# A change to a kernel

A Trainium2 kernel in Tile. Each change is traced through the code before it is run; then its result is given, and at the end why.

## The inputs

From the reference program:

~~~python
kernel_name = 'mk_seq_preln_d1_jaxref_r4_56402a'
_drawn_inputs = setup_inputs
def setup_inputs(seed: int=0):
    np.random.seed(seed)
    _w = jnp.asarray
    def _L0_attn_setup():
        import jax, jax.numpy as jnp
        import numpy as np
        EMBED_DIM = 512
        NUM_HEADS = 32
        HEAD_DIM = EMBED_DIM // NUM_HEADS
        BATCH = 2
        SEQ_LEN = 512
        key = jax.random.key(seed)
        ks = jax.random.split(key, 5)
        scale = 1.0 / np.sqrt(EMBED_DIM)
        x = jax.random.normal(ks[0], (BATCH, SEQ_LEN, EMBED_DIM), dtype=jnp.float32)
        Wq = jax.random.normal(ks[1], (EMBED_DIM, EMBED_DIM), dtype=jnp.float32) * scale
        Wk = jax.random.normal(ks[2], (EMBED_DIM, EMBED_DIM), dtype=jnp.float32) * scale
        Wv = jax.random.normal(ks[3], (EMBED_DIM, EMBED_DIM), dtype=jnp.float32) * scale
        Wo = jax.random.normal(ks[4], (EMBED_DIM, EMBED_DIM), dtype=jnp.float32) * scale
        return {'x': x, 'Wq': Wq, 'Wk': Wk, 'Wv': Wv, 'Wo': Wo}
    _L0_attn_in = _L0_attn_setup()
    def _L0_ffn_setup():
        import jax, jax.numpy as jnp
        import numpy as np
        HIDDEN = 512
        INTER = 1376
        LUT_SIZE = 16
        def _ghost_linear(x, idx, lut):
            w = lut[idx]
            return jnp.einsum('bsh,oh->bso', x, w)
        key = jax.random.key(seed)
        k_x, k_lut, k_g, k_u, k_d = jax.random.split(key, 5)
        x = jax.random.normal(k_x, (2, 1024, HIDDEN), dtype=jnp.float32)
        lut = jax.random.normal(k_lut, (LUT_SIZE,), dtype=jnp.float32) * 0.02
        gate_idx = jax.random.randint(k_g, (INTER, HIDDEN), 0, LUT_SIZE, dtype=jnp.int32)
        up_idx = jax.random.randint(k_u, (INTER, HIDDEN), 0, LUT_SIZE, dtype=jnp.int32)
        down_idx = jax.random.randint(k_d, (HIDDEN, INTER), 0, LUT_SIZE, dtype=jnp.int32)
        return {'x': x, 'lut': lut, 'gate_idx': gate_idx, 'up_idx': up_idx, 'down_idx': down_idx}
    _L0_ffn_in = _L0_ffn_setup()
    _d = {'L0_attn_x': _L0_attn_in['x'], 'L0_attn_Wq': _L0_attn_in['Wq'], 'L0_attn_Wk': _L0_attn_in['Wk'], 'L0_attn_Wv': _L0_attn_in['Wv'], 'L0_attn_Wo': _L0_attn_in['Wo'], 'L0_ffn_lut': _L0_ffn_in['lut'], 'L0_ffn_gate_idx': _L0_ffn_in['gate_idx'], 'L0_ffn_up_idx': _L0_ffn_in['up_idx'], 'L0_ffn_down_idx': _L0_ffn_in['down_idx']}
    _x0 = _d['L0_attn_x']
    _d['L0_attn_x'] = jax.random.normal(jax.random.fold_in(jax.random.key(seed), 1), (2, 2048, 512), dtype=_x0.dtype)
    del _x0
    return _d
def setup_inputs(seed=0):
    import zlib
    import numpy as np
    out = dict(_drawn_inputs(seed))
    spreads = {}
    factors = {}
    for name, (base, spread) in spreads.items():
        noise = np.random.default_rng([zlib.crc32(name.encode()), seed]).standard_normal(out[name].shape)
        drawn = base * np.exp(spread * noise) if base else spread * noise
        out[name] = jnp.asarray(drawn.astype(out[name].dtype))
    for name, factor in factors.items():
        out[name] = (out[name] * factor).astype(out[name].dtype)
    return out
~~~

## The kernel

This version passes the check below. Parts that the changes do not touch are left out, as marked.

~~~python
from contextlib import ExitStack
import concourse.bass as bass
import concourse.tile as tile
from concourse import mybir
from concourse._compat import with_exitstack
from concourse.masks import make_identity
F32 = mybir.dt.float32
BF16 = mybir.dt.bfloat16
I32 = mybir.dt.int32
I16 = mybir.dt.int16
AF = mybir.ActivationFunctionType
ALU = mybir.AluOpType
AX = mybir.AxisListType
ENG = mybir.EngineType
PSUM = bass.MemoryType.PSUM
DRAM = bass.MemoryType.DRAM
P = 128
H = 256
EPS = 1e-5
QK_SCALE = 0.25
@with_exitstack
def tile_attn_ffn(
# ... lines 23 to 34 left out
):
    nc = tc.nc
    B, S, E = x.shape
    KB = E // P
    NLUT = lut.shape[1]
    INTER = down_idx.shape[0]
    J = 4
    CH = J * P
    NCH = B * S // CH
    CPB = S // CH
    NBLK = NCH * J
    NPR = NCH // 2
    FT = [(f, min(P, INTER - f)) for f in range(0, INTER, P)]
    NFT = len(FT)
    NPAIR = NFT // 2
    assert E == 512 and NLUT == 16 and S % CH == 0 and NFT == 2 * NPAIR + 1
    assert B == 2 and NCH == 8
    Q = 32
# ... lines 53 to 56 left out
    )
    const = ctx.enter_context(tc.tile_pool(name="const", bufs=1))
    small = ctx.enter_context(tc.tile_pool(name="small", bufs=3))
    wdp = ctx.enter_context(tc.tile_pool(name="wdp", bufs=1))
    dram = ctx.enter_context(tc.tile_pool(name="dram", bufs=1, space=DRAM))
    ident = const.tile([P, P], F32, tag="ident", name="ident")
    lut_sb = const.tile([P, NLUT], F32, tag="lut", name="lut_sb")
    lut_x = const.tile([P, NLUT // 2], I32, tag="lutx", name="lut_x")
    eps_sb = const.tile([P, 1], F32, tag="eps", name="eps_sb")
    lut_i = lut_sb.bitcast(I32)
    wd = wdp.tile([P, NFT, E], F32, tag="wd", name="wd")
    nd = dram.tile([NCH, P, KB, J, P], F32, tag="nd", name="nd")
    xnd = dram.tile([NCH, P, KB, J, P], F32, tag="xnd", name="xnd")
    hd = dram.tile([NCH, NFT, P, CH], F32, tag="hd", name="hd")
    keep = tc.alloc_tile_pool(name="keep", bufs=1)
    def room(tag, name):
        return keep.tile([P, J, E], F32, tag=tag, name=name)
    wgu = tc.alloc_tile_pool(name="wgu", bufs=1)
    sums = tc.alloc_tile_pool(name="sums", bufs=10)
    gub = tc.alloc_tile_pool(name="gub", bufs=1, side="right")
    xnp = tc.alloc_tile_pool(name="xnp", bufs=1, side="right")
    def sub(dest, a, b):
        nc.vector.tensor_tensor(dest, a, b, ALU.subtract)
    def add(dest, a, b):
        nc.vector.tensor_tensor(dest, a, b, ALU.add)
    class Norm:
        def __init__(self, c, name, back=None):
            self.name, self.back = f"{name}{c}", back
            if back:
                self.std, self.mean = back.rstd, back.nmr
            self.rstd = const.tile([P, J], F32, tag=f"rstd_{self.name}", name=f"rstd_{self.name}")
            self.nmr = const.tile([P, J], F32, tag=f"nmr_{self.name}", name=f"nmr_{self.name}")
            self.minus, self.scale = -1.0, 1.0
        def stats(self, j, block):
            if j == 0:
                self.mv = small.tile([P, J, 2], F32, tag="mv", name=f"mv_{self.name}")
                self.r0 = small.tile([P, J], F32, tag="r0", name=f"r0_{self.name}")
                self.q = small.tile([P, J], F32, tag="q", name=f"q_{self.name}")
            st = small.tile([P, 6], F32, tag="st", name=f"st_{self.name}_{j}")
            nc.vector.bn_stats(st, block)
            nc.vector.bn_aggr(self.mv[:, j, :], st)
        def sums(self, j, total, block):
            if j == 0:
                self.mv = small.tile([P, J, 2], F32, tag="mv", name=f"mv_{self.name}")
                self.r0 = small.tile([P, J], F32, tag="r0", name=f"r0_{self.name}")
                self.q = small.tile([P, J], F32, tag="q", name=f"q_{self.name}")
            mean, var = self.mv[:, j, 0:1], self.mv[:, j, 1:2]
            junk = xnp.tile([P, E], BF16, tag="junk", name=f"junk_{self.name}_{j}", bufs=1)
            nc.scalar.mul(mean, total, -1.0 / E)
            nc.scalar.activation(junk, block, AF.Square, bias=mean, accum_out=var)
            self.minus, self.scale = 1.0, 1.0 / E
        def sqrt(self, a, b):
            nc.scalar.activation(self.r0[:, a:b], self.mv[:, a:b, 1], AF.Sqrt, bias=eps_sb, scale=self.scale)
        def first(self, block):
            self.xn = xnp.tile([P, KB, 2, P], F32, tag="xn", name=f"xn_{self.name}_0", bufs=2)
            x = block.rearrange("p (i e) -> p i e", i=KB)
            half = KB // 2
            self.rest(0, 1, lambda: nc.vector.tensor_scalar(
                self.xn[:, half:, 0, :], x[:, half:, :], self.mv[:, 0, 0:1], self.rstd[:, 0:1],
                ALU.subtract, ALU.mult,
            ))
            nc.scalar.activation(
                self.xn[:, :half, 0, :], x[:, :half, :], AF.Identity,
                bias=self.nmr[:, 0:1], scale=self.rstd[:, 0:1],
            )
        def rest(self, a, b, between=lambda: None):
            r0, q = self.r0[:, a:b], self.q[:, a:b]
            mean, var = self.mv[:, a:b, 0], self.mv[:, a:b, 1]
            rstd, nmr = self.rstd[:, a:b], self.nmr[:, a:b]
            stt = nc.vector.scalar_tensor_tensor
            nc.vector.reciprocal(r0, r0)
            if self.scale != 1.0:
                nc.vector.tensor_scalar_mul(var, var, self.scale)
            stt(q, var, EPS, r0, ALU.add, ALU.mult)
            stt(q, q, -0.5, r0, ALU.mult, ALU.mult)
            stt(rstd, q, 1.5, r0, ALU.add, ALU.mult)
            between()
            stt(nmr, mean, self.minus, rstd, ALU.mult, ALU.mult)
            if self.back:
                nc.vector.reciprocal(self.std[:, a:b], rstd)
                nc.vector.tensor_scalar_mul(self.mean[:, a:b], mean, -self.minus)
        def pair(self, j, block, quarters=False):
            if j % 2 == 0:
                self.xn = xnp.tile([P, KB, 2, P], F32, tag="xn", name=f"xn_{self.name}_{j}", bufs=2)
            to = self.xn[:, :, j % 2, :]
            if quarters:
                to = to.rearrange("p i (m a) -> p m i a", a=Q)
                block = block.rearrange("p (m i a) -> p m i a", i=KB, a=Q)
            else:
                block = block.rearrange("p (i e) -> p i e", i=KB)
            self.normed(j, block, to)
            return self.xn
        def store(self, j, dest):
            if j % 2:
                nc.scalar.dma_start(dest[:, :, j - 1 : j + 1, :], self.xn)
        def undone(self, j, xn, to):
            nc.scalar.activation(
                to.rearrange("p (m i a) -> p i m a", i=KB, a=Q),
                xn.rearrange("p i (m a) -> p i m a", a=Q), AF.Identity,
                bias=self.mean[:, j : j + 1], scale=self.std[:, j : j + 1],
            )
        def normed(self, j, block, to):
            nc.scalar.activation(
                to, block, AF.Identity, bias=self.nmr[:, j : j + 1],
                scale=self.rstd[:, j : j + 1],
            )
    class Job:
        def __init__(self, name, rows, cols, load, dest, after, gate):
            self.name, self.rows, self.cols = name, rows, cols
            self.load, self.dest, self.after, self.gate = load, dest, after, gate
        def fetch(self, queue=nc.gpsimd):
            self.idx = gub.tile([P, 512], I32, tag="idx", name=f"idx_{self.name}", bufs=2)[
                : self.rows, : self.cols
            ]
            self.load(queue, self.idx)
        def cast(self):
            self.b3 = self.bits("b3", 2)
            nc.scalar.copy(self.b3, self.idx)
        def bits(self, tag, bufs):
            t = gub.tile([P, 512], I16, tag=tag, name=f"{tag}_{self.name}", bufs=bufs)
            return t[: self.rows, : self.cols]
        def ops(self):
            rows, f, idx, b3 = self.rows, self.cols / 1024, self.idx, self.b3
            vec = nc.vector
            w = self.dest()
            b1, b2 = self.bits("b1", 1), self.bits("b2", 1)
            vec.tensor_scalar(b1, b3, 2, None, ALU.bitwise_and)
            vec.tensor_scalar(b2, b3, 4, None, ALU.bitwise_and)
            yield 0.2 + 0.54 * f
            vec.tensor_scalar(idx, idx, 31, 31, ALU.logical_shift_left, ALU.arith_shift_right)
            yield 0.1 + 0.55 * f
            vec.tensor_scalar(b3, b3, 8, None, ALU.bitwise_and)
            yield 0.1 + 0.27 * f
            masks = [None, b1, b2, b3]
            def pick(level, at, dest):
                if level == 1:
                    k = at // 2
                    vec.tensor_scalar(
                        dest.bitcast(I32), idx, lut_x[:rows, k : k + 1],
                        lut_i[:rows, at : at + 1], ALU.bitwise_and, ALU.bitwise_xor,
                    )
                    yield 0.2 + 0.55 * f
                    return
                yield from pick(level - 1, at, dest)
                half = 1 << (level - 1)
                t = gub.tile(
                    [P, 512], F32, tag="pick", name=f"{self.name}_{level}_{at}", bufs=3
                )[:rows, : self.cols]
                yield from pick(level - 1, at + half, t)
                vec.copy_predicated(dest, masks[level - 1], t)
                yield 0.1 + 1.17 * f
            yield from pick(4, 0, w)
            yield from self.after()
    gw, gu = {}, {}
    l2a, l2b = {}, {}
    passed = [0]
    def gate_job(f):
        f0, rows = FT[f]
        n = KB * rows
        def load(queue, idx):
            queue.dma_start(idx, gate_idx[:, KB * f0 : KB * f0 + n])
        def dest():
            t = wgu.tile([P, KB, P], F32, tag="wg", name=f"wg_{f}", bufs=3)
            gw[f] = t.rearrange("p k r -> p (k r)")[:, :n]
            return gw[f]
        def after():
            gw[f] = gw[f].rearrange("p (k r) -> p k r", k=KB)
            if f % 2 and f > 1:
                t = wgu.tile([P, 4, P], F32, tag="l", name=f"l_{f}", bufs=1)
                a11, a12 = gw[f - 1][:, 2, :], gw[f - 1][:, 3, :]
                a21, a22 = gw[f][:, 2, :], gw[f][:, 3, :]
                s1, s2, s3, s4 = (t[:, q, :] for q in range(4))
                for op, d, u, v in (
                    (add, s1, a21, a22), (sub, s2, s1, a11), (sub, s3, a11, a21), (sub, s4, a12, s2)
                ):
                    op(d, u, v)
                    yield 0.25
                l2a[f // 2] = {"22": a22, "S1": s1, "S2": s2, "S3": s3, "S4": s4}
        return Job(f"g{f}", P, n, load, dest, after, lambda: f < 3 + passed[0])
    def up_job(f):
        f0, rows = FT[f]
        n = KB * rows
        up = []
        def load(queue, idx):
            queue.dma_start(idx, up_idx[:, KB * f0 : KB * f0 + n])
        def dest():
            t = wgu.tile([P, KB, P], F32, tag="wu", name=f"wu_{f}", bufs=2)
            up.append(t.rearrange("p k r -> p (k r)")[:, :n])
            return up[0]
        def after():
            g, u = gw[f], up[0].rearrange("p (k r) -> p k r", k=KB)
            t = wgu.tile([P, 3, 2, P], F32, tag="s", name=f"s_{f}", bufs=2)
            a11, a12, a21, a22 = g[:, 0:2, :], g[:, 2:4, :], u[:, 0:2, :], u[:, 2:4, :]
            s1, s2, s4 = (t[:, q, :, :rows] for q in range(3))
            for op, d, v, w in (
                (add, s1, a21, a22), (sub, s2, s1, a11), (sub, a21, a11, a21), (sub, s4, a12, s2)
            ):
                op(d, v, w)
                yield 0.42
            gu[f] = {"11": a11, "12": a12, "S3": a21, "22": a22, "S1": s1, "S2": s2, "S4": s4}
            if f == NFT - 1:
                t = wgu.tile([P, 4, P], F32, tag="l", name=f"l_{f}", bufs=1)
                both, minus = t[:, 0, :rows], t[:, 1, :rows]
                add(both, a12[:, 0, :], a12[:, 1, :])
                nc.vector.tensor_scalar_mul(minus, a12[:, 0, :], -1.0)
                yield 0.42
                gu[f]["both"], gu[f]["minus"] = both, minus
        return Job(f"u{f}", P, n, load, dest, after, lambda: f < 2 + passed[0])
    def down_job(i):
        f0, rows = FT[i]
        return Job(
            f"wd{i}", rows, E, lambda queue, idx: queue.dma_start(idx, down_idx[f0 : f0 + rows, :]),
            lambda: wd[:rows, i, :], lambda: iter(()), lambda: True,
        )
    jobs = [job(f) for f in range(2) for job in (gate_job, up_job)]
    jobs += [down_job(i) for i in range(6)]
    for f in range(2, NFT - 1, 2):
        jobs += [gate_job(f), up_job(f), gate_job(f + 1), up_job(f + 1), down_job(5 + f // 2)]
    jobs += [gate_job(NFT - 1), up_job(NFT - 1), down_job(NFT - 1)]
    assert len(jobs) == 3 * NFT
    def looked_up():
        for i, job in enumerate(jobs):
            while not job.gate():
                yield None
            if i == 0:
                job.cast()
            for k, cost in enumerate(job.ops()):
                yield cost
                if k == 9 and i + 1 < len(jobs):
                    jobs[i + 1].cast()
            if i + 2 < len(jobs):
                jobs[i + 2].fetch()
    lookup = looked_up()
    owed = [0.0]
    def pump(us):
        owed[0] = min(owed[0] + us, 2 * us + 1.0)
        while owed[0] > 0:
            cost = next(lookup, None)
            if cost is None:
                return
            owed[0] -= cost
# ... lines 298 to 300 left out
    nc.sync.dma_start(xc[1], xr[1])
    nc.sync.dma_start(lut_sb, lut.to_broadcast([P, NLUT]))
    for c in range(2, 4):
        nc.sync.dma_start(xc[c], xr[c])
    jobs[0].fetch(nc.sync)
    for c in range(4, NCH):
        nc.sync.dma_start(xc[c], xr[c])
    jobs[1].fetch(nc.sync)
    def load_weight(src, tag, name):
        t = room(tag, name)
        nc.sync.dma_start(t, src.rearrange("(k p) f -> p k f", p=P))
        return t
    nc.gpsimd.memset(eps_sb, EPS)
    make_identity(nc, ident)
    nc.scalar.activation(small.tile([P, 1], F32, tag="warm", name="warm"), eps_sb, AF.Sqrt)
    pps = tc.alloc_tile_pool(name="pps", bufs=1, space=PSUM)
    def bank(name):
        return pps.tile([P, E], F32, tag="ps", name=name, bufs=8)
    idle = bank("idle")
    for i in range(3):
        nc.tensor.matmul(
            idle.rearrange("p (k r) -> p k r", k=KB), ident,
            ident.unsqueeze(1).to_broadcast([P, KB, P]), start=True, stop=True,
        )
    ln1 = [Norm(c, "a") for c in range(NCH)]
    ln2 = [Norm(c, "f", back=ln1[c]) for c in range(NCH)]
    gp = {}
    STORED = 3
# ... lines 329 to 341 left out
    class Operand(dict):
        def __init__(self, name, todo):
            self.name, self.todo = name, [lambda op=op: op() for op in todo]
        def new(self, tag):
            self[tag] = sums.tile([P, 2, H], F32, tag="e", name=f"{tag}_{self.name}")
            return self[tag]
    def left(t, name, order=("S2", "S4", "S1")):
        a11, a21 = t[:, 0:2, :H], t[:, 0:2, H:]
        a12, a22 = t[:, 2:4, :H], t[:, 2:4, H:]
        def s3():
            for tag in order:
                o.new(tag)
            sub(a21, a11, a21)
            o.update({"11": a11, "12": a12, "22": a22, "S3": a21})
# ... lines 356 to 363 left out
        def t3():
            for tag in order:
                o.new(tag)
            sub(b12, b22, b12)
            o.update({"11": b11, "21": b21, "22": b22, "T3": b12})
# ... lines 369 to 374 left out
    def gram_out(b):
        gs[b] = room(f"sq{b}", f"g_{b}")
        for i in range(KB):
            nc.scalar.copy(gs[b][:, i, i * P :], gp[b][i][:, i * P :])
    def gram_mirror(b):
        g, copies = gs[b], []
        for m in range(1, KB):
            ps = bank(f"gt_{b}_{m}")
            for i in range(m):
                nc.tensor.transpose(
                    ps[:, i * P : (i + 1) * P], g[:, i, m * P : (m + 1) * P], ident
                )
            copies.append(lambda d=g[:, m, : m * P], u=ps[:, : m * P]: nc.scalar.copy(d, u))
        return copies
    def stats1(c, *js):
        for j in js:
            ln1[c].stats(j, xc[c][:, j, :])
# ... lines 392 to 405 left out
    def second(a):
        stats1(1, a, a + 1)
        ln1[1].sqrt(a, a + 2)
        ln1[1].rest(a, a + 2)
    second(0)
    lut_pairs = lut_i.rearrange("p (k two) -> p k two", two=2)
    ahead = []
    to_store = [divmod(k, J) for k in range(STORED * J)]
    def n_stored():
        c, j = to_store.pop(0)
        t = sums.tile([P, E], F32, tag="e", name=f"n_{c}_{j}")
        ln1[c].normed(j, xc[c][:, j, :], t)
        nc.scalar.dma_start(nd[c][:, :, j, :], t.rearrange("p (i e) -> p i e", i=KB))
    for c in range(1, NCH):
        for j in range(J):
# ... lines 421 to 433 left out
            elif ahead and c > STORED + 2:
                for op in ahead[:4]:
                    op()
                del ahead[:4]
            else:
                pump(1.9)
            if c == 1 and j == 1:
                nc.vector.tensor_tensor(
                    lut_x, lut_pairs[:, :, 0], lut_pairs[:, :, 1], ALU.bitwise_xor
                )
            if c == CPB and j == 1:
                gram_out(0)
            if c == CPB + 1 and j == 3:
                wk_sb = load_weight(wk, "a0", "wk_sb")
                wq_sb = load_weight(wq, "a1", "wq_sb")
                wk_ops = right(wk_sb, "wk")
                ahead += wk_ops.todo
            if c == CPB and j == 3:
                copies = gram_mirror(0)
            if c == CPB + 1 and j == 1:
                for copy in copies:
                    copy()
                g_ops = [left(gs[0], "g_0")]
                ahead += g_ops[0].todo
    class Square:
        def __init__(self, a, b, dest, name):
            self.a, self.b, self.name = a, b, name
            self.c11, self.c12 = dest[:, 0:2, :H], dest[:, 0:2, H:]
            self.c21, self.c22 = dest[:, 2:4, :H], dest[:, 2:4, H:]
        def mm(self, ps, a, b, first):
            for m in range(2):
                for k in range(2):
                    nc.tensor.matmul(
                        ps[:, m, :], self.a[a][:, k, m * P : (m + 1) * P], self.b[b][:, k, :],
                        start=first and m == k == 0, stop=k == 1,
                        skip_group_check=not (first and m == 0),
                    )
        def view(self, tag):
            return bank(f"{tag}_{self.name}").rearrange("p (m h) -> p m h", m=2)
        def a1(self):
            self.u = self.view("ea")
            self.mm(self.u, "11", "11", True)
            nc.scalar.copy(self.c11, self.u)
        def c1(self):
            self.v = self.view("ec")
            self.mm(self.v, "S3", "T3", True)
            nc.scalar.copy(self.c22, self.v)
        def a2(self):
            self.mm(self.u, "S2", "T2", False)
            nc.scalar.copy(self.c21, self.u)
        def b1(self):
            w = self.view("eb")
            self.mm(w, "12", "21", True)
            add(self.c11, w, self.c11)
        def c2(self):
            self.mm(self.v, "22", "T4", False)
            add(self.c21, self.v, self.c21)
        def a3(self):
            self.mm(self.u, "S1", "T1", False)
            add(self.c22, self.u, self.c22)
        def a4(self):
            self.mm(self.u, "S4", "22", False)
            nc.scalar.copy(self.c12, self.u)
    before = [None]
    def square(a, b, dest, name, beside, rate=(0.7,) * 7):
        u = Square(a, b, dest, name)
        last, before[0] = before[0], u
        stages = [u.a1, u.c1, last.a4 if last else lambda: None, u.a2, u.b1, u.c2, u.a3]
        for i, stage in enumerate(stages):
            stage()
            for op in beside.get(i, ()):
                op()
            pump(rate[i])
    class Softmax:
        def __init__(self, a, name):
            self.a, self.name = a, name
            def cols(tag):
                return small.tile([P, KB], F32, tag=tag, name=f"{tag}_{name}")
            self.mx, self.nb, self.sum, self.inv = (cols(t) for t in ("mx", "nb", "sum", "inv"))
        def exp(self, h):
            r = slice(2 * h, 2 * h + 2)
            nc.vector.reduce_max(self.mx[:, r], self.a[:, r, :], axis=AX.X)
            nc.vector.tensor_scalar_mul(self.nb[:, r], self.mx[:, r], -QK_SCALE)
            for m in range(2 * h, 2 * h + 2):
                nc.scalar.activation(
                    self.a[:, m, :], self.a[:, m, :], AF.Exp, bias=self.nb[:, m : m + 1],
                    scale=QK_SCALE, accum_out=self.sum[:, m : m + 1],
                )
        def end(self, h):
            r = slice(2 * h, 2 * h + 2)
            nc.vector.reciprocal(self.inv[:, r], self.sum[:, r])
            for m in range(2 * h, 2 * h + 2):
                nc.scalar.activation(
                    self.a[:, m, :], self.a[:, m, :], AF.Copy, scale=self.inv[:, m : m + 1]
                )
# ... lines 529 to 574 left out
    def block(k):
        return xc[k // J][:, k % J, :]
    def reload(t, rows, queue):
        rows = rows.rearrange("(t b) i j e -> i b t (j e)", b=Q)
        t = t.rearrange("p t (j e) -> p t (j e)", e=P)
        for i in range(KB):
            queue.dma_start(t[i * Q : (i + 1) * Q], rows[i])
        return t.rearrange("p t (j m a) -> p j m t a", j=J, a=Q)
    def turn(to, t):
        nc.vector.transpose(to.rearrange("p m (t b) -> p m t b", b=Q), t)
    N_AT = ("a0", "a1", "a0", "a1", "a2", "a3", "a1", "a3")
    def n_load(c):
        nls[c] = reload(room(N_AT[c], f"nl_{c}"), nd[c], nc.sync)
    def n_turned(k):
        if k < NBLK:
            nTs[k] = sums.tile([P, KB, P], F32, tag="e", name=f"nT_{k}")
            turn(nTs[k], nls[k // J][:, k % J])
    def y_product(k):
        ys[k] = bank(f"y_{k}")
        m = m_sb[k // (J * CPB)]
        for i in range(KB):
            nc.tensor.matmul(
                ys[k], nTs[k][:, i, :], m[:, i, :], start=(i == 0), stop=(i == KB - 1)
            )
    def added(k):
        c, j = divmod(k, J)
        total = small.tile([P, 1], F32, tag="total", name=f"total_{k}")
        nc.vector.scalar_tensor_tensor(
            block(k), ys[k], 1.0, block(k), ALU.mult, ALU.add, accum_out=total
        )
        ln2[c].sums(j, total, block(k))
        if j == J - 1:
            ln2[c].sqrt(0, J)
    def f_normed(k):
        c, j = divmod(k, J)
        ln2[c].pair(j, block(k), quarters=True)
        ln2[c].store(j, xnd[c])
    def f_place(k):
        c, j = divmod(k, J)
        if j == 0:
            xb[c] = room(f"x{c - 1}" if c else "a0", f"xb_{c}")
        return xb[c][:, :, j * P : (j + 1) * P]
    def f_load(c):
        fls[c] = reload(room(f"x{c}", f"fl_{c}"), xnd[c], nc.gpsimd)
    def f_turned(k):
        turn(f_place(k), fls[k // J][:, k % J])
    def f_sums(p):
        r = {}
        def half(tag, h):
            if tag not in r:
                r[tag] = halves.get(tag)
                if r[tag] is None:
                    r[tag] = halves[tag] = room(tag, f"xT_{tag}")
            return r[tag][:, 2 * h : 2 * h + 2, :]
        t1, t2, t4 = (half(*at) for at in SUMS_AT[p])
# ... lines 630 to 641 left out
    SUMS_AT = [
# ... lines 643 to 647 left out
    LAG = 16
    def side(k):
# ... lines 650 to 659 left out
        if 0 <= k - LAG - 2 * J < 4:
            next(f_pairs[0])
    f_pairs = {p: f_sums(p) for p in range(NPR)}
    m_sb = [room(f"sq{b}", f"m_{b}") for b in range(B)]
    square(wv_ops, t1_ops[0], m_sb[0], "m_0", {4: t1_ops[1].todo[:2], 5: t1_ops[1].todo[2:]})
    square(wv_ops, t1_ops[1], m_sb[1], "m_1", {
        0: [lambda: n_load(0)], 4: [lambda: n_turned(0)],
    })
    for k in range(NBLK):
# ... lines 669 to 671 left out
        if k == 0:
            before[0].a4()
            n_turned(1)
            n_load(1)
        else:
            if k % J == 3 and k // J + 2 < NCH:
                n_load(k // J + 2)
            side(k)
        pump(1.6 if k < LAG else 1.0)
    pps.release()
    sums.release()
    ffn = tc.alloc_tile_pool(name="ffn", bufs=1, reuse_waits="tile")
    fps = tc.alloc_tile_pool(name="fps", bufs=1, space=PSUM, reuse_waits="tile")
    def psum(tag, name):
        return fps.tile([P, E], F32, tag=tag, name=name, bufs=1 if tag in "xy" else 2)
    def l2_sums(g):
        x11, x21 = xb[4 * g][:, 2, :], xb[4 * g][:, 3, :]
        x12, x22 = xb[4 * g + 2][:, 2, :], xb[4 * g + 2][:, 3, :]
        t = x2p.tile([P, 3, CH], F32, tag=f"l{g}", name=f"l2b_{g}")
        t1, t2, t4 = (t[:, q, :] for q in range(3))
        l2b[g] = {"11": x11, "21": x21, "22": x22, "T1": t1, "T2": t2, "T3": x12, "T4": t4}
        return [
            lambda: sub(t1, x12, x11), lambda: sub(t2, x22, t1),
            lambda: sub(x12, x22, x12), lambda: sub(t4, x21, t2),
        ]
    def mm(ps, pairs, first):
        for i, (lhsT, rhs) in enumerate(pairs):
            nc.tensor.matmul(
                ps, lhsT, rhs, start=first and i == 0, stop=i == len(pairs) - 1,
                skip_group_check=not first,
            )
    two = {}
    class GateUp:
        def __init__(self, f, p):
            self.f, self.p, self.rows = f, p, FT[f][1]
            self.name = f"{f}_{p}"
            self.role = 2 * (f % 2) + p % 2 if 1 < f < NFT - 1 else None
        def pairs(self, a, b):
            return [(gu[self.f][a][:, kk, :], xs[self.p][b][:, kk, :]) for kk in range(2)]
        def view(self, tag):
            return psum(tag, f"{tag}_g_{self.name}")[: self.rows, :]
        def temp(self, tag, bufs=1):
            t = ffn.tile([P, CH], F32, tag=tag, name=f"{tag}_{self.name}", bufs=bufs)
            return t[: self.rows, :]
        def store(self, h, c):
            nc.sync.dma_start(hd[c, self.f, : self.rows, :], h)
        def a1(self):
            self.a = self.view("a")
            mm(self.a, self.pairs("11", "11"), True)
            self.p1 = self.temp("p1")
            nc.scalar.copy(self.p1, self.a)
        def c1(self):
            self.c = self.view("c")
            mm(self.c, self.pairs("S3", "T3"), True)
            self.p7 = self.temp("p7")
            nc.scalar.copy(self.p7, self.c)
        def a2(self):
            mm(self.a, self.pairs("S2", "T2"), False)
            self.u2 = self.temp("u2")
            nc.scalar.copy(self.u2, self.a)
        def c2(self):
            mm(self.c, self.pairs("22", "T4"), False)
            add(self.u2, self.c, self.u2)
        def pair(self, a, b):
            return [(l2a[self.f // 2][a], l2b[self.p // 2][b])]
        def kept(self, tag):
            return x2p.tile([P, CH], F32, tag=f"{tag}{self.p // 2}", name=f"{tag}_{self.name}")
        def extra1(self):
            if self.role == 1:
                mm(two["x"], self.pair("S2", "T2"), False)
                two["r6", self.p // 2] = r6 = self.kept("r6")
                nc.scalar.copy(r6, two["x"])
            elif self.role == 2:
                two["y"] = self.view("y")
                mm(two["y"], self.pair("S3", "T3"), True)
                r5 = two["r5", self.p // 2]
                add(r5, two["y"], r5)
        def extra2(self):
            if self.role == 1:
                mm(two["x"], self.pair("S1", "T1"), False)
                two["r5", self.p // 2] = r5 = self.kept("r5")
                nc.scalar.copy(r5, two["x"])
        def b(self):
            self.h0 = h0 = self.temp("h0", 2)
            g = self.p // 2
            if self.role is None:
                b = self.view("b")
                if self.f == NFT - 1 and self.p % 2:
                    x22, t3 = l2b[g]["22"], l2b[g]["T3"]
                    w = gu[self.f]
                    mm(b, [(w["both"], x22), (w["minus"], t3)], True)
                else:
                    mm(b, self.pairs("12", "21"), True)
                add(h0, b, self.p1)
            elif self.role == 0:
                two["x"] = self.view("x")
                mm(two["x"], [(gw[self.f][:, 2, :], l2b[g]["11"])], True)
                b = self.view("b")
                mm(b, [(gw[self.f][:, 3, :], l2b[g]["21"])], True)
                add(h0, two["x"], self.p1)
                add(h0, b, h0)
            elif self.role == 1:
                mm(two["x"], self.pair("S4", "22"), False)
                add(h0, two["x"], self.p1)
            elif self.role == 2:
                mm(two["y"], self.pair("22", "T4"), False)
                add(h0, two["r6", g], self.p1)
                add(h0, two["y"], h0)
            else:
                add(h0, two["r5", g], self.p1)
            nc.scalar.activation(h0, h0, AF.Silu)
        def a3(self):
            mm(self.a, self.pairs("S1", "T1"), False)
            self.c22 = self.temp("c22")
            add(self.c22, self.a, self.p7)
        def first(self):
            nc.vector.tensor_tensor(self.h0, self.h0, self.u2, ALU.mult)
            self.store(self.h0, 2 * self.p)
        def a4(self):
            mm(self.a, self.pairs("S4", "22"), False)
            self.h1 = self.temp("h1", 2)
            nc.scalar.activation(self.h1, self.a, AF.Silu)
        def end(self):
            nc.vector.tensor_tensor(self.h1, self.h1, self.c22, ALU.mult)
            self.store(self.h1, 2 * self.p + 1)
    class Line:
        def __init__(self, between):
            self.last, self.between = None, between
        def run(self, u, final=False):
            u.a1()
            self.between()
# ... lines 803 to 805 left out
            last, self.last = self.last, u
            if last is not None:
                last.a4()
                self.between()
# ... lines 810 to 812 left out
            u.c2()
            if last is not None:
                last.end()
            self.between()
            one, two = (u.a3, u.b) if final else (u.b, u.a3)
            one()
            self.between()
            two()
            u.first()
            self.between()
        def flush(self):
            self.last.a4()
            self.last.end()
            self.last = None
    todo = []
    def between():
        if todo:
            todo.pop(0)()
            pump(0.3)
        else:
            pump(1.0)
    def late(i, turned=(), pair=None):
        def ops():
            if i < 8:
                side(NBLK + i)
            for k in turned:
                f_turned(k)
            if pair is not None:
                next(f_pairs[pair])
        todo.append(ops)
# ... lines 843 to 849 left out
    hps = {}
    def down_sums(pool):
        ops = []
        for i in range(NPAIR):
            t = pool.tile([P, 3, H], F32, tag=f"t{i}", name=f"dT_{i}")
            t1, t2, t4 = (t[:, q, :] for q in range(3))
            b11, b12 = wd[:, 2 * i, :H], wd[:, 2 * i, H:]
            b21, b22 = wd[:, 2 * i + 1, :H], wd[:, 2 * i + 1, H:]
            wd_ops.append(
                {"11": b11, "T3": b12, "21": b21, "22": b22, "T1": t1, "T2": t2, "T4": t4}
            )
            ops += [
                lambda v=(t1, b12, b11): sub(*v), lambda v=(t2, b22, t1): sub(*v),
                lambda v=(b12, b22, b12): sub(*v), lambda v=(t4, b21, t2): sub(*v),
            ]
        return ops
    class Hidden:
        ROOMS = [("a0", "x0", "a1"), ("a2", "a3", "x3")]
        def __init__(self, c):
            self.c = c
            self.tiles = []
            for i in range(NPAIR):
                h = hps[c % 2].tile([P, 2, CH], F32, tag=f"h{i}", name=f"h_{c}_{i}")
                nc.sync.dma_start(h, hd[c, 2 * i : 2 * i + 2].rearrange("o p t -> p o t"))
                self.tiles.append(h)
        def rest_of(self):
            c, rows = self.c, FT[NFT - 1][1]
            self.hr = hps[c % 2].tile([P, CH], F32, tag="hr", name=f"hr_{c}")[:rows]
            nc.sync.dma_start(self.hr, hd[c, NFT - 1, :rows, :])
        def sums(self):
            c, rows = self.c, FT[NFT - 1][1]
            places = []
            for tag in self.ROOMS[c % 2]:
                t = room(tag, f"hs_{c}_{tag}").rearrange("p j (q h) -> p (j q) h", h=H)
                places += [t[:, 0:3, :], t[:, 3:6, :]]
            self.pairs, ops = [], []
            for h, s in zip(self.tiles, places):
                a11, a21 = h[:, 0, :H], h[:, 0, H:]
                a12, a22 = h[:, 1, :H], h[:, 1, H:]
                s1, s2, s4 = (s[:, q, :] for q in range(3))
                self.pairs.append(
                    {"11": a11, "12": a12, "S3": a21, "22": a22, "S1": s1, "S2": s2, "S4": s4}
                )
                ops += [
                    lambda v=(s1, a21, a22): add(*v), lambda v=(s2, s1, a11): sub(*v),
                    lambda v=(a21, a11, a21): sub(*v), lambda v=(s4, a12, s2): sub(*v),
                ]
            h, s = self.hr, places[NPAIR][:rows, 0, :]
            self.rest = {"1": h[:, :H], "2": h[:, H:], "12": s}
            ops.append(lambda v=(s, h[:, :H], h[:, H:]): sub(*v))
            return ops
    class Down:
        def __init__(self, h, jj):
            self.h, self.c, self.jj, self.name = h, h.c, jj, f"{h.c}_{jj}"
            self.r = []
            if h.c % 2 == 0 and jj == 0:
                for q in range(2):
                    rows_in[q] = room(f"x{1 + q}", f"r_{h.c}_{q}")
            if not normed_in:
                normed_in.append(room("sq0", "xn_back"))
            self.n = [normed_in[0][:, 2 * jj + i, :] for i in range(2)]
            self.n = [t.rearrange("p (i e) -> p i e", i=KB) for t in self.n]
            for i, j in enumerate((jj, 2 + jj)):
                nc.sync.dma_start(self.n[i], xnd[h.c][:, :, j, :])
                self.r.append(rows_in[h.c % 2][:, 2 * jj + i, :])
        def rows(self):
            for i, j in enumerate((self.jj, 2 + self.jj)):
                ln2[self.c].undone(j, self.n[i], self.r[i])
        def at(self, a):
            return a[:, self.jj * P : (self.jj + 1) * P]
        def pairs(self, a, b):
            return [(self.at(self.h.pairs[i][a]), wd_ops[i][b]) for i in range(NPAIR)]
        def rest(self, a, b):
            rows = FT[NFT - 1][1]
            w = wd[:rows, NFT - 1, :]
            return [(self.at(self.h.rest[a]), w[:, :H] if b == "1" else w[:, H:])]
        def view(self, tag):
            return psum(tag, f"{tag}_d_{self.name}")[:, :H]
        def temp(self, tag):
            return dtp.tile([P, H], F32, tag="dt", name=f"{tag}_d_{self.name}")
        def onto(self, r, e, v):
            q = self.r[r][:, e * H : (e + 1) * H]
            add(q, q, v)
        def store_half(self, e):
            o, r = outr[self.c][:, self.jj, :], self.r[0]
            if self.c < NCH - 1 or self.jj == 0:
                if e:
                    nc.sync.dma_start(o, r)
            else:
                nc.sync.dma_start(o[:, e * H : (e + 1) * H], r[:, e * H : (e + 1) * H])
        def a1(self):
            self.a = self.view("a")
            mm(self.a, self.pairs("11", "11"), True)
            p1 = self.temp("p1")
            nc.scalar.copy(p1, self.a)
            self.onto(0, 0, p1)
        def c1(self):
            self.cc = self.view("c")
            mm(self.cc, self.pairs("S3", "T3"), True)
            p7 = self.temp("p7")
            nc.scalar.copy(p7, self.cc)
            self.onto(1, 1, p7)
        def a2(self):
            mm(self.a, self.pairs("S2", "T2"), False)
            u2 = self.temp("u2")
            nc.scalar.copy(u2, self.a)
            self.onto(1, 0, u2)
        def c2(self):
            mm(self.cc, self.pairs("22", "T4") + self.rest("2", "1"), False)
            self.onto(1, 0, self.cc)
        def b(self):
            b = self.view("b")
            mm(b, self.pairs("12", "21") + self.rest("1", "1"), True)
            self.onto(0, 0, b)
            self.store_half(0)
        def a3(self):
            mm(self.a, self.pairs("S1", "T1") + self.rest("2", "2"), False)
            self.onto(1, 1, self.a)
            nc.sync.dma_start(outr[self.c][:, 2 + self.jj, :], self.r[1])
        def a4(self):
            mm(self.a, self.pairs("S4", "22") + self.rest("12", "2"), False)
            self.onto(0, 1, self.a)
            self.store_half(1)
        def first(self):
            pass
        extra1 = extra2 = first
        def end(self):
            pass
    rows_in, normed_in = {}, []
    def by_two(ops):
        return [
            lambda v=ops[i : i + 2]: [op() for op in v] for i in range(0, len(ops), 2)
        ]
    units = [(0, 0), (1, 0), (0, 1), (0, 2), (0, 3), (1, 1), (1, 2), (1, 3)]
    units += [(f, p) for f in range(2, NFT) for p in range(NPR)]
    line = Line(between)
    for f, p in units:
        while f not in gu or 1 < f < NFT - 1 and p and f // 2 not in l2a:
            next(lookup)
        assert p in xs
        if f == NFT - 1 and p == 0:
            assert not todo and next(lookup, None) is None
            x2p.release()
            gub.release()
            for name in ("hp0", "dT"):
                hps[name] = tc.alloc_tile_pool(
                    name=name, bufs=1, side="right", reuse_waits="tile"
                )
            hps[0] = hps["hp0"]
            h = Hidden(0)
            todo += by_two(down_sums(hps["dT"]))
        if f == NFT - 1 and p == 1:
            h.rest_of()
            todo += by_two(h.sums())
        if f == NFT - 1 and p == 3:
            units = [Down(h, 0)]
        line.run(GateUp(f, p), final=(f, p) == (NFT - 1, NPR - 1))
        if p == NPR - 1:
            passed[0] = f + 1
        if (f, p) == (1, 1):
            xnp.release()
            x2p = tc.alloc_tile_pool(name="x2p", bufs=1, side="right", reuse_waits="tile")
        if f == 1 and p % 2:
            todo += l2_sums(p // 2)
    for op in todo:
        op()
    todo.clear()
    dtp = hps["dt"] = None
    for c in range(NCH):
        nxt = None
        for jj in range(2):
            if c == 0 and jj == 0:
                units[0].rows()
                line.flush()
                ffn.release()
                wgu.release()
                hps[1] = tc.alloc_tile_pool(name="hp1", bufs=1, reuse_waits="tile")
                dtp = tc.alloc_tile_pool(name="dt", bufs=6, reuse_waits="tile")
# ... lines 1028 to 1031 left out
            if jj == 0:
                units.append(Down(h, 1))
            elif nxt is not None:
                units.append(Down(nxt, 0))
                todo += by_two(nxt.sums())
            line.run(u, final=nxt is None and jj == 1)
            if units:
                units[0].rows()
        for op in todo:
            op()
        todo.clear()
        h = nxt
    line.flush()
    for pool in (dtp, hps[1], keep, hps["dT"], hps["hp0"]):
        pool.release()
    fps.release()
_ORDER = ["x", "wq", "wk", "wvT", "wo", "lut", "gate_idx", "up_idx", "down_idx"]
def _by_blocks(idx):
    import numpy as np
    blocks = []
    for f in range(0, idx.shape[0], P):
        b = idx[f : f + P]
        blocks.append(b.reshape(b.shape[0], -1, P).transpose(2, 1, 0).reshape(P, -1))
    return np.ascontiguousarray(np.concatenate(blocks, axis=1))
def kernel(**inputs):
# ... lines 1057 to 1073 left out
    for name in _ORDER:
        v = np.ascontiguousarray(given[name])
        arrays[f"in_{name}_dram"] = v
        args.append(
            nc.dram_tensor(
# ... lines 1079 to 1081 left out
    out = nc.dram_tensor("out_0_dram", a["L0_attn_x"].shape, F32, kind="ExternalOutput").ap()
# ... lines 1083 to 1087 left out
~~~

## The check

Each version is built for the chip and then run in the instruction-level simulator with its race detector on. The run must end, and the outputs must be finite and agree with the reference within bounds. A version can fail by a data race, a semaphore race, a deadlock, NaN or inf, wrong values, a read of memory that it has not written, or a refusal by the build. The simulator fills memory that was never written with NaN and refuses most reads of bytes that still belong to an earlier tile. Tile gives a tile its slot at its first write; tiles of one tag take their slots in the order in which the code first writes them, while other ready work may be reordered; a deadlock over slots is found when the kernel is built.

## Change 1, to the kernel above

~~~diff
--- before.py
+++ after.py
@@ -63,6 +63,8 @@
     lut_sb = const.tile([P, NLUT], F32, tag="lut", name="lut_sb")
     lut_x = const.tile([P, NLUT // 2], I32, tag="lutx", name="lut_x")
     eps_sb = const.tile([P, 1], F32, tag="eps", name="eps_sb")
+    lut_h = const.tile([P, NLUT, 2], F32, tag="luth", name="lut_h")
+    lut_d = const.tile([P, NLUT // 2, 2], F32, tag="lutd", name="lut_d")
     lut_i = lut_sb.bitcast(I32)
     wd = wdp.tile([P, NFT, E], F32, tag="wd", name="wd")
     nd = dram.tile([NCH, P, KB, J, P], F32, tag="nd", name="nd")
@@ -161,6 +163,7 @@
                 scale=self.rstd[:, j : j + 1],
             )
     class Job:
+        scalar = False
         def __init__(self, name, rows, cols, load, dest, after, gate):
             self.name, self.rows, self.cols = name, rows, cols
             self.load, self.dest, self.after, self.gate = load, dest, after, gate
@@ -176,6 +179,54 @@
             t = gub.tile([P, 512], I16, tag=tag, name=f"{tag}_{self.name}", bufs=bufs)
             return t[: self.rows, : self.cols]
         def ops(self):
+            return self.shared_ops() if self.scalar else self.vector_ops()
+        def shared_ops(self):
+            rows, f, b3 = self.rows, self.cols / 1024, self.b3
+            vec = nc.vector
+            w = self.dest()
+            b0, b1, b2 = self.bits("b0", 1), self.bits("b1", 1), self.bits("b2", 1)
+            def by_bit0(at, dest):
+                d = dest.bitcast(I16).rearrange("p (c h) -> p c h", h=2)
+                for h in range(2):
+                    nc.scalar.activation(
+                        d[:, :, h], b0, AF.Identity, bias=lut_h[:rows, at, h : h + 1],
+                        scale=lut_d[:rows, at // 2, h : h + 1],
+                    )
+            def temp(tag, bufs=1):
+                t = gub.tile([P, 512], F32, tag=tag, name=f"{tag}_{self.name}", bufs=bufs)
+                return t[:rows, : self.cols]
+            def both(mask, dest, t):
+                vec.copy_predicated(dest, mask, t)
+                return 0.15 + 1.17 * f
+            vec.tensor_scalar(b0, b3, 1, None, ALU.bitwise_and)
+            vec.tensor_scalar(b1, b3, 2, None, ALU.bitwise_and)
+            by_bit0(0, w)
+            t0 = temp("k1", 2)
+            by_bit0(2, t0)
+            yield 0.54
+            vec.tensor_scalar(b2, b3, 4, None, ALU.bitwise_and)
+            vec.tensor_scalar(b3, b3, 8, None, ALU.bitwise_and)
+            t4, t6 = temp("k2", 2), temp("k1", 2)
+            by_bit0(4, t4)
+            by_bit0(6, t6)
+            yield 0.54
+            t8 = temp("k3")
+            by_bit0(8, t8)
+            yield both(b1, w, t0)
+            t10 = temp("k1", 2)
+            by_bit0(10, t10)
+            yield both(b1, t4, t6)
+            t12 = temp("k2", 2)
+            by_bit0(12, t12)
+            yield both(b2, w, t4)
+            t14 = temp("k1", 2)
+            by_bit0(14, t14)
+            yield both(b1, t8, t10)
+            yield both(b1, t12, t14)
+            yield both(b2, t8, t12)
+            yield both(b3, w, t8)
+            yield from self.after()
+        def vector_ops(self):
             rows, f, idx, b3 = self.rows, self.cols / 1024, self.idx, self.b3
             vec = nc.vector
             w = self.dest()
@@ -200,7 +251,8 @@
                 yield from pick(level - 1, at, dest)
                 half = 1 << (level - 1)
                 t = gub.tile(
-                    [P, 512], F32, tag="pick", name=f"{self.name}_{level}_{at}", bufs=3
+                    [P, 512], F32, tag="k" + str(level - 1), name=f"{self.name}_{level}_{at}",
+                    bufs=1 if level == 4 else 2,
                 )[:rows, : self.cols]
                 yield from pick(level - 1, at + half, t)
                 vec.copy_predicated(dest, masks[level - 1], t)
@@ -268,12 +320,15 @@
             f"wd{i}", rows, E, lambda queue, idx: queue.dma_start(idx, down_idx[f0 : f0 + rows, :]),
             lambda: wd[:rows, i, :], lambda: iter(()), lambda: True,
         )
+    SHARED = 6
     jobs = [job(f) for f in range(2) for job in (gate_job, up_job)]
     jobs += [down_job(i) for i in range(6)]
     for f in range(2, NFT - 1, 2):
         jobs += [gate_job(f), up_job(f), gate_job(f + 1), up_job(f + 1), down_job(5 + f // 2)]
     jobs += [gate_job(NFT - 1), up_job(NFT - 1), down_job(NFT - 1)]
     assert len(jobs) == 3 * NFT
+    for job in jobs[SHARED:]:
+        job.scalar = True
     def looked_up():
         for i, job in enumerate(jobs):
             while not job.gate():
@@ -282,7 +337,7 @@
                 job.cast()
             for k, cost in enumerate(job.ops()):
                 yield cost
-                if k == 9 and i + 1 < len(jobs):
+                if k == (5 if job.scalar else 9) and i + 1 < len(jobs):
                     jobs[i + 1].cast()
             if i + 2 < len(jobs):
                 jobs[i + 2].fetch()
@@ -441,6 +496,11 @@
                 nc.vector.tensor_tensor(
                     lut_x, lut_pairs[:, :, 0], lut_pairs[:, :, 1], ALU.bitwise_xor
                 )
+                nc.vector.tensor_copy(
+                    lut_h, lut_sb.bitcast(I16).rearrange("p (e h) -> p e h", h=2)
+                )
+                by_two = lut_h.rearrange("p (k two) h -> p k two h", two=2)
+                sub(lut_d, by_two[:, :, 1, :], by_two[:, :, 0, :])
             if c == CPB and j == 1:
                 gram_out(0)
             if c == CPB + 1 and j == 3:
~~~

### Trace

**Step 1: the diff in order.**
- `const`: new tags `luth` ([P,16,2] F32) and `lutd` ([P,8,2] F32).
- `Job.scalar = False`; `ops` now dispatches to `shared_ops` or `vector_ops`.
- `shared_ops`: new `gub` tag `b0` (I16, 1 buffer), tags `k1` (2), `k2` (2), `k3` (1), and ScalarE `activation` calls that write I16 halves.
- `vector_ops`: tag `pick` (3 buffers) becomes `k1`/`k2` (2 each) and `k3` (1).
- `SHARED = 6`: jobs from index 6 on are flagged; their cast of the next job moves to k == 5.
- Table setup at c == 1, j == 1: a `tensor_copy` I16 to F32 into `lut_h`, then a `sub` into `lut_d`.

**Step 2: is the half-word arithmetic exact?** `scale=lut_d[:rows, at // 2, h]`, `bias=lut_h[:rows, at, h]`, input `b0` in {0, 1}. For at = 0 this gives half(0) + b0·(half(1) − half(0)); for at = 14 it uses entries 14 and 15 with index 7 of `lut_d`. Signed halves lie in ±32768 and a difference is at most 65535, all exact in fp32. The affine is one fp32 multiply-add and the result fits I16. `d = dest.bitcast(I16).rearrange("p (c h) -> p c h", h=2)` has 2·cols elements, so `d[:, :, h]` matches `b0` in count. The outputs lie in SBUF at 2-byte alignment, and scale and bias are [P,1] operands. Values are exact.

**Step 3: the selection tree.** After bit 0: w = 0/1, t0 = 2/3, t4, t6, t8, t10, t12, t14. `both(b1, w, t0)`, `both(b1, t4, t6)`, `both(b2, w, t4)` cover 0–7; `both(b1, t8, t10)`, `both(b1, t12, t14)`, `both(b2, t8, t12)` cover 8–15; `both(b3, w, t8)` joins them. `b3` is masked with 8 only after `b0`, `b1` and `b2` were taken from it. The tree is right.

**Step 4: table setup before use.** The shared jobs start at index 6. Is `lut_h` written in code before them? Six vector jobs must run first, each with 15 picks and copies besides masks, while the setup stands at c == 1, j == 1. One job costs many pump units, so the setup comes long before job 6. The local `by_two` is rebound by `def by_two(ops)` before the later calls, so the name causes no harm.

**Step 5: slots inside a shared job.** `k1` order: t0, t6, t10, t14. t10 needs t0 free; `yield both(b1, w, t0)` is written before `by_bit0(10, t10)`. t14 needs t6 free; `both(b1, t4, t6)` precedes it. `k2` holds t4 and t12 in two slots. `k3` holds t8, and the next job's t8 waits for `both(b3, w, t8)`. In `vector_ops`, one tile per level is live, so 2, 2 and 1 suffice. No slot cycle appears here.

**Step 6: cast and fetch.** Shared yields number 0 to 8 before `after()`, so k == 5 is always reached. At that point job i+1 casts into the second `b3` slot, the one of job i−1. `idx` of i+2 is fetched after job i ends and its cast has been issued. This closes.

**Step 7: ScalarE now writes the `wg`/`wu` slots.** The gates stay `f < 3 + passed[0]` and `f < 2 + passed[0]`. The delayed `a4` of (f−2, 3) still reads `wu` and `s`, so the first `by_bit0(0, w)` may wait for that matmul. That matmul depends on earlier PSUM copies and adds, not on the new ACT writes. Part of `Line.run` is left out; the printed part shows no cycle.

**Step 8: space growth.** Old `gub`: idx 4096 + b3 2048 + b1, b2 2048 + pick 6144 = 14336 bytes. New: idx 4096 + b3 2048 + b0, b1, b2 3072 + k1 4096 + k2 4096 + k3 2048 = 19456. Growth is 5120 bytes, plus 128 + 64 in `const`. Every phase needs a sum against 224 − 16 = 208 KiB, that is 212992 bytes, the usable size per partition that the Trainium skill's SBUF page gives approximately.

**Step 9: fixed parts.** `const`: ident 512, lut 64, lutx 32, eps 32, 32 tags `rstd`/`nmr` at 32 padded bytes = 1024, new 192: 1856. `small`: ten printed tags × 3 × 32 = 960. `wd`: 11·512·4 = 22528. `keep`: x0–x7, a0–a3, sq0, sq1, 14 rooms of 8192 = 114688. `wgu`: wg 6144 + wu 4096 + s 6144 + l 2048 = 18432. Total 158464.

**Step 10: attention phase.** Adding `sums` 20480, `gub` 19456 and `xnp` (junk 1024 + xn 8192 = 9216) gives 207616. It fits.

**Step 11: FFN phase.** After unit (1,1), `x2p` replaces `xnp` on the right while `gub` lives on until `f == NFT - 1`. `ffn`: p1, p7, u2, c22 8192 + h0, h1 two each 8192 = 16384. `x2p`: `l0`, `l1` of 3·512·4 = 6144 each, 12288; `r50`, `r51`, `r60`, `r61` 8192; 20480 together. Sum: 158464 + 16384 + 19456 + 20480 = 214784. That exceeds 212992 by 1792 bytes. Before the change it was 209472, which fits.

**Step 12: does the result hang on padding or on the limit?** Without any padding, `const` and `small` shrink by about 1020 bytes, leaving about 770 too many. As a cross-check, the passing code's start of the down phase holds `hp0` 22528 + `dT` 15360 with `ffn` and `wgu`: 158272 + 16384 + 37888 = 212544, only 448 under 212992. The kernel was therefore already packed to that limit, and all rooms are accounted for without contradiction. With the change this phase is 212736 and still fits; only the phase with `gub` beside `x2p` does not. Tags in left-out lines could only add to the sum.

**Step 13: weighing.** Arithmetic, tree, slots and setup order close. The space excess is certain on every schedule if the limit is 208 KiB, and it is met when the kernel is built, ahead of any run. The remaining doubt is the exact usable size. The forecast is that the build refuses the kernel for lack of SBUF when `x2p` is placed beside the enlarged `gub`.

Verdict before the run: the build refuses it (chance of passing: 10 in 100).

### Result

The version was refused by the build.

~~~text
ValueError: Not enough space for pool "x2p" with 20 kb per partition, max_allocated=0 in MemoryType.SB. There was 18.09375 kb per partition left
  Pool allocated at kernel.py:1071
  line 1144, in kernel: tile_attn_ffn(tc, *args, out)
~~~

## Trying a fix

Step 11 found it: `x2p` needs 20 KiB and 18.09375 KiB are left beside the enlarged `gub`, 1952 bytes short. One `k2` slot is 2048 bytes. Dropping it requires `t12` to be written after `t4` is last read, hence the move.

~~~diff
--- before.py
+++ after.py
@@ -207,5 +207,5 @@
             vec.tensor_scalar(b2, b3, 4, None, ALU.bitwise_and)
             vec.tensor_scalar(b3, b3, 8, None, ALU.bitwise_and)
-            t4, t6 = temp("k2", 2), temp("k1", 2)
+            t4, t6 = temp("k2"), temp("k1", 2)
             by_bit0(4, t4)
             by_bit0(6, t6)
@@ -217,7 +217,7 @@
             by_bit0(10, t10)
             yield both(b1, t4, t6)
-            t12 = temp("k2", 2)
+            yield both(b2, w, t4)
+            t12 = temp("k2")
             by_bit0(12, t12)
-            yield both(b2, w, t4)
             t14 = temp("k1", 2)
             by_bit0(14, t14)
@@ -253,5 +253,5 @@
                 t = gub.tile(
                     [P, 512], F32, tag="k" + str(level - 1), name=f"{self.name}_{level}_{at}",
-                    bufs=1 if level == 4 else 2,
+                    bufs=2 if level == 2 else 1,
                 )[:rows, : self.cols]
                 yield from pick(level - 1, at + half, t)
~~~

`x2p` then has 20576 bytes for 20480. Later `hp0` and `dT` need 37888 of 18528 + 19456 = 37984, so 96 bytes remain in both phases. The single `k2` slot is always freed by a copy written earlier, in `vector_ops` too, so no slot cycle follows. The main risk is a fault that the refusal hid, such as a value problem in the new half-word writes. Chance of passing: 84 in 100.

The patched version deadlocked.

~~~text
DeadlockException: Deadlock detected!
Tile l_10_4457 (needed by I-4458, InstTensorTensor from kernel.py::83) is waiting for a slot of tag 'l' of pool 'wgu' (bufs=1); all of that tag's slots are held by l_9_4022.
If the tiles on a line above must be live at the same time, raise bufs= for their tag or give some of them another tag.
  line 1143, in kernel: with tile.TileContext(nc) as tc:
~~~

### A second try, on top of the first

The space fault is gone; a fault it hid shows. `l_10` is the `t` of `up_job(10)`, written from `passed[0]` = 9 on. The one `l` slot holds `l_9`, whose last read is `extra1` of unit (9,2), on `S3`. A shared job costs about 6.2 units plus 1.68 for its sums, so `add(both, ...)` likely lands near the end of unit (9,0). It then waits on VectorE for a matmul whose earlier PSUM banks VectorE must empty. A second `l` slot needs 2048 bytes where 96 remain, and a gate a whole column later would break the drained-lookup assert at (10,0). But with 96 rows, n = 384, so row 3 of the 512-column `wg_10` and `wu_10` tiles is unused. `both` and `minus` fit there and need no slot of `l`.

~~~diff
--- before.py
+++ after.py
@@ -270,4 +270,5 @@
         def dest():
             t = wgu.tile([P, KB, P], F32, tag="wg", name=f"wg_{f}", bufs=3)
+            gw["last"] = t
             gw[f] = t.rearrange("p k r -> p (k r)")[:, :n]
             return gw[f]
@@ -295,4 +296,5 @@
             t = wgu.tile([P, KB, P], F32, tag="wu", name=f"wu_{f}", bufs=2)
             up.append(t.rearrange("p k r -> p (k r)")[:, :n])
+            up.append(t)
             return up[0]
         def after():
@@ -308,6 +310,6 @@
             gu[f] = {"11": a11, "12": a12, "S3": a21, "22": a22, "S1": s1, "S2": s2, "S4": s4}
             if f == NFT - 1:
-                t = wgu.tile([P, 4, P], F32, tag="l", name=f"l_{f}", bufs=1)
-                both, minus = t[:, 0, :rows], t[:, 1, :rows]
+                assert n <= 3 * P
+                both, minus = gw["last"][:, 3, :rows], up[1][:, 3, :rows]
                 add(both, a12[:, 0, :], a12[:, 1, :])
                 nc.vector.tensor_scalar_mul(minus, a12[:, 0, :], -1.0)
~~~

The wait on `l_9` disappears, and `wg_10` and `wu_10` have their slots by then. Columns 384 to 479 overlap no weight in use, and no later tile takes those slots. Space is unchanged. `l_9` itself got its slot in the failed build, and nothing traced before it changes. Risks are another slot wait behind this one, since the shared jobs run ahead of the old pace, and values that no run has yet compared. Chance of passing: 77 in 100.

The patched version passed the check.

The patched version passed, so the check found no fault behind these two; it was not run on a chip. The patch cures both and keeps the change; it gives up one `k2` slot, and `t12` now follows `both(b2, w, t4)`. "A shared job costs about 6.2 units" holds for 512 columns; `u10` has 384, so about 5.2 before its sums. Placing `add(both, ...)` near unit (9,0)'s end, and the VectorE wait, rested on left-out `Line.run` lines.

## Why change 1 failed

Pools that live together must fit in a partition; the message gives that rule and the code gives the sizes. Before the change `gub` was 5120 bytes and `const` 192 bytes smaller, so `x2p` fitted.

The second rule concerns pace. Where all slots of a tag are held, a new tile's first write must stand in the code after the last read of the tile whose slot it takes, unless that read can complete while the write waits. The gate `f < 2 + passed[0]` counts whole columns of units and does not ensure that order for `l`. Nothing else in the printed lines ties `up_job(10)` to unit (9,2).

What likely protected these lines was the larger yield costs of `vector_ops`: about 7.9 units for 384 columns and 9.7 for 512, against 5.2 and 6.2 in `shared_ops`. Larger costs make the lookup advance less per `pump`. The patched version needs no such pace for `l_10`, because `both` and `minus` no longer use tag `l`.

On a chip. The build refuses this version, so no program exists and nothing reaches a chip.

The trace in hindsight. The forecast was right, by the real cause. Steps 8 to 11 decided it: `gub` at 19456 beside `x2p` at 20480.

The trace's sums leave 212992 − 194304 = 18688 bytes for `x2p`. The message gives 18528, so 160 bytes are unaccounted for; the left-out lines or the approximate limit may hold them. The result settles the doubt about the usable size that step 13 left, to within that.

The 14 rooms of `keep` in step 9 rested partly on left-out `SUMS_AT` lines, and the near match supports them. Steps 5 and 7 looked at the slots of the `k` tags and of `wg` and `wu`; the patched version built and ran with those, with one `k2` slot fewer. One clause of step 7 is false: the delayed `a4` reads `S4`, which lies in `s`, and an operand of `xs`, but nothing in `wu`. Neither step followed tag `l`, whose slot wait came to light once the space fitted, so step 13 said too much when it wrote that the slots close. The pass also bears out steps 2 to 4 on the values, the tree and the table setup.

To carry over. When a change adds tags or buffers to a long-lived pool, add up in bytes every phase in which that pool stands beside another. Here the phase that overflowed began after the one in which the new tiles were first used. When it also alters the costs that pace interleaved work, check each tag that this work writes, those with a single slot first, against the last read of the tile whose slot the new one takes.
